# Moving the in-loop layernorm normalise and the softmax reciprocal spread from the Vector engine to GpSimd in the attention phase

A Trainium2 kernel in raw Bass, reviewed for correctness before it was run.

## The reference

~~~python
import numpy as np
import jax
import jax.numpy as jnp
def _softmax(x, axis=-1):
    return jax.nn.softmax(x, axis=axis)
def _gelu(x):
    return jax.nn.gelu(x, approximate=True)
def _silu(x):
    return jax.nn.silu(x)
def _sigmoid(x):
    return jax.nn.sigmoid(x)
def _layernorm(x, axis=-1, eps=1e-05):
    m = jnp.mean(x, axis=axis, keepdims=True)
    v = jnp.var(x, axis=axis, keepdims=True)
    return (x - m) / jnp.sqrt(v + eps)
def _scatter_add(tgt, idx, src, axis=0):
    return tgt.at[idx].add(src)
def _segment_sum(src, seg, n):
    return jax.ops.segment_sum(src, seg, n)
kernel_name = 'mk_macaron_d1_jaxref_r4_77af8a'
def setup_inputs(seed: int=0):
    np.random.seed(seed)
    _w = jnp.asarray
    def _L0_attn_setup():
        import jax, jax.numpy as jnp
        import numpy as np
        import math
        B, S, HID = (2, 1000, 256)
        H, W, STRIDE = (16, 128, 64)
        D = HID // H
        key = jax.random.key(seed)
        ks = jax.random.split(key, 10)
        std = 0.02
        inp = {'hidden_states': jax.random.normal(ks[0], (B, S, HID), dtype=jnp.float32), 'Wq': jax.random.normal(ks[1], (HID, HID), dtype=jnp.float32) * std, 'bq': jnp.zeros((HID,), dtype=jnp.float32), 'Wk': jax.random.normal(ks[2], (HID, HID), dtype=jnp.float32) * std, 'bk': jnp.zeros((HID,), dtype=jnp.float32), 'Wv': jax.random.normal(ks[3], (HID, HID), dtype=jnp.float32) * std, 'bv': jnp.zeros((HID,), dtype=jnp.float32), 'Wo': jax.random.normal(ks[4], (HID, HID), dtype=jnp.float32) * std, 'bo': jnp.zeros((HID,), dtype=jnp.float32), 'pos_bias': jax.random.normal(ks[5], (H, W, W), dtype=jnp.float32) * std}
        return inp
    _L0_attn_in = _L0_attn_setup()
    def _L0_ffn_setup():
        import jax, jax.numpy as jnp
        import numpy as np
        D_MODEL = 256
        FFN_DIM = 512
        NUM_EXPERTS = 8
        NUM_GROUPS = 4
        EXPERTS_PER_GROUP = NUM_EXPERTS // NUM_GROUPS
        TOP_K = 2
        GROUPS_TOP_K = 1
        EPS = 1e-09
        def _topk_normalized(scores, k):
            vals, idx = jax.lax.top_k(scores, k)
            vals = vals / (jnp.sum(vals, axis=-1, keepdims=True) + EPS)
            return (vals, idx)
        key = jax.random.key(seed)
        ks = jax.random.split(key, 6)
        B, S = (2, 256)
        x = jax.random.normal(ks[0], (B, S, D_MODEL), dtype=jnp.float32)
        sd = 0.02
        macro_w = jax.random.normal(ks[1], (D_MODEL, NUM_GROUPS), dtype=jnp.float32) * sd
        micro_w = jax.random.normal(ks[2], (NUM_GROUPS, D_MODEL, EXPERTS_PER_GROUP), dtype=jnp.float32) * sd
        gate_w = jax.random.normal(ks[3], (NUM_EXPERTS, D_MODEL, FFN_DIM), dtype=jnp.float32) * sd
        up_w = jax.random.normal(ks[4], (NUM_EXPERTS, D_MODEL, FFN_DIM), dtype=jnp.float32) * sd
        down_w = jax.random.normal(ks[5], (NUM_EXPERTS, FFN_DIM, D_MODEL), dtype=jnp.float32) * sd
        return {'x': x, 'macro_w': macro_w, 'micro_w': micro_w, 'gate_w': gate_w, 'up_w': up_w, 'down_w': down_w}
    _L0_ffn_in = _L0_ffn_setup()
    _d = {'L0_attn_hidden_states': _L0_attn_in['hidden_states'], 'L0_attn_Wq': _L0_attn_in['Wq'], 'L0_attn_bq': _L0_attn_in['bq'], 'L0_attn_Wk': _L0_attn_in['Wk'], 'L0_attn_bk': _L0_attn_in['bk'], 'L0_attn_Wv': _L0_attn_in['Wv'], 'L0_attn_bv': _L0_attn_in['bv'], 'L0_attn_Wo': _L0_attn_in['Wo'], 'L0_attn_bo': _L0_attn_in['bo'], 'L0_attn_pos_bias': _L0_attn_in['pos_bias'], 'L0_ffn_macro_w': _L0_ffn_in['macro_w'], 'L0_ffn_micro_w': _L0_ffn_in['micro_w'], 'L0_ffn_gate_w': _L0_ffn_in['gate_w'], 'L0_ffn_up_w': _L0_ffn_in['up_w'], 'L0_ffn_down_w': _L0_ffn_in['down_w']}
    _x0 = _d['L0_attn_hidden_states']
    _d['L0_attn_hidden_states'] = jax.random.normal(jax.random.fold_in(jax.random.key(seed), 1), (8, 512, 256), dtype=_x0.dtype)
    del _x0
    return _d
def reference(L0_attn_hidden_states, L0_attn_Wq, L0_attn_bq, L0_attn_Wk, L0_attn_bk, L0_attn_Wv, L0_attn_bv, L0_attn_Wo, L0_attn_bo, L0_attn_pos_bias, L0_ffn_macro_w, L0_ffn_micro_w, L0_ffn_gate_w, L0_ffn_up_w, L0_ffn_down_w):
    def _L0_attn_ref(hidden_states, Wq, bq, Wk, bk, Wv, bv, Wo, bo, pos_bias):
        import jax, jax.numpy as jnp
        import numpy as np
        import math
        B, S, HID = (2, 1000, 256)
        H, W, STRIDE = (16, 128, 64)
        D = HID // H
        Bb, Ss, Hid = hidden_states.shape
        scale = 1.0 / math.sqrt(D)
        def split_heads(x):
            return x.reshape(Bb, Ss, H, D).transpose(0, 2, 1, 3)
        q = split_heads(hidden_states @ Wq + bq)
        k = split_heads(hidden_states @ Wk + bk)
        v = split_heads(hidden_states @ Wv + bv)
        n_win = (Ss - W) // STRIDE + 1
        starts = jnp.arange(n_win) * STRIDE
        idx = starts[:, None] + jnp.arange(W)
        qw = q[:, :, idx]
        kw = k[:, :, idx]
        vw = v[:, :, idx]
        scores = jnp.einsum('bhnqd,bhnkd->bhnqk', qw, kw) * scale + pos_bias[None, :, None]
        probs = jax.nn.softmax(scores, axis=-1)
        ow = jnp.einsum('bhnqk,bhnkd->bhnqd', probs, vw)
        flat = idx.reshape(-1)
        merged = jnp.zeros((Bb, H, Ss, D), dtype=ow.dtype).at[:, :, flat].add(ow.reshape(Bb, H, -1, D))
        counts = jnp.zeros((Ss,), dtype=jnp.float32).at[flat].add(1.0)
        ls = Ss - W
        qt, kt, vt = (q[:, :, ls:], k[:, :, ls:], v[:, :, ls:])
        st = jnp.einsum('bhqd,bhkd->bhqk', qt, kt) * scale + pos_bias[None]
        ot = jnp.einsum('bhqk,bhkd->bhqd', jax.nn.softmax(st, axis=-1), vt)
        merged = merged.at[:, :, ls:].add(ot)
        counts = counts.at[ls:].add(1.0)
        merged = merged / jnp.clip(counts, 1.0, None)[None, None, :, None]
        ctx = merged.transpose(0, 2, 1, 3).reshape(Bb, Ss, Hid)
        return ctx @ Wo + bo
    def _L0_ffn_ref(x, macro_w, micro_w, gate_w, up_w, down_w):
        import jax, jax.numpy as jnp
        import numpy as np
        D_MODEL = 256
        FFN_DIM = 512
        NUM_EXPERTS = 8
        NUM_GROUPS = 4
        EXPERTS_PER_GROUP = NUM_EXPERTS // NUM_GROUPS
        TOP_K = 2
        GROUPS_TOP_K = 1
        EPS = 1e-09
        def _topk_normalized(scores, k):
            vals, idx = jax.lax.top_k(scores, k)
            vals = vals / (jnp.sum(vals, axis=-1, keepdims=True) + EPS)
            return (vals, idx)
        B, S, D = x.shape
        T = B * S
        xf = x.reshape(T, D)
        macro_scores = jax.nn.sigmoid(xf @ macro_w)
        mv, mi = _topk_normalized(macro_scores, GROUPS_TOP_K)
        macro_full = jnp.sum(jax.nn.one_hot(mi, NUM_GROUPS, dtype=xf.dtype) * mv[..., None], axis=1)
        micro_scores = jax.nn.sigmoid(jnp.einsum('td,gde->tge', xf, micro_w))
        uv, ui = _topk_normalized(micro_scores, TOP_K)
        micro_full = jnp.sum(jax.nn.one_hot(ui, EXPERTS_PER_GROUP, dtype=xf.dtype) * uv[..., None], axis=2)
        w = (macro_full[:, :, None] * micro_full).reshape(T, NUM_EXPERTS)
        gate = jax.nn.silu(jnp.einsum('td,edf->tef', xf, gate_w))
        up = jnp.einsum('td,edf->tef', xf, up_w)
        h = gate * up
        out = jnp.einsum('te,tef,efd->td', w, h, down_w)
        return out.reshape(B, S, D)
    x = L0_attn_hidden_states
    x = x + 0.5 * _L0_ffn_ref(_layernorm(x, axis=-1), L0_ffn_macro_w, L0_ffn_micro_w, L0_ffn_gate_w, L0_ffn_up_w, L0_ffn_down_w)
    x = x + _L0_attn_ref(_layernorm(x, axis=-1), L0_attn_Wq, L0_attn_bq, L0_attn_Wk, L0_attn_bk, L0_attn_Wv, L0_attn_bv, L0_attn_Wo, L0_attn_bo, L0_attn_pos_bias)
    x = x + 0.5 * _L0_ffn_ref(_layernorm(x, axis=-1), L0_ffn_macro_w, L0_ffn_micro_w, L0_ffn_gate_w, L0_ffn_up_w, L0_ffn_down_w)
    return x
_drawn_inputs = setup_inputs
def setup_inputs(seed=0):
    import zlib
    import numpy as np
    out = dict(_drawn_inputs(seed))
    spreads = {'L0_attn_bq': (0.0, 0.8),
     'L0_attn_bk': (0.0, 0.8),
     'L0_attn_bv': (0.0, 0.1),
     'L0_attn_bo': (0.0, 0.1)}
    factors = {'L0_attn_Wq': 8.0,
     'L0_attn_Wk': 8.0,
     'L0_attn_Wv': 6.928,
     'L0_attn_pos_bias': 8.0,
     'L0_ffn_macro_w': 3.918,
     'L0_ffn_micro_w': 8.0,
     'L0_ffn_gate_w': 3.431,
     'L0_ffn_up_w': 3.39,
     'L0_ffn_down_w': 3.387}
    for name, (base, spread) in spreads.items():
        noise = np.random.default_rng([zlib.crc32(name.encode()), seed]).standard_normal(out[name].shape)
        drawn = base * np.exp(spread * noise) if base else spread * noise
        out[name] = jnp.asarray(drawn.astype(out[name].dtype))
    for name, factor in factors.items():
        out[name] = (out[name] * factor).astype(out[name].dtype)
    return out
~~~

## The kernel before

This version passed the check below.

Parts that the change does not touch are left out, as marked.

~~~python
import concourse.bass as bass
from concourse import mybir
from contextlib import ExitStack
F32 = mybir.dt.float32
I32 = mybir.dt.int32
F16 = mybir.dt.float16
ALU = mybir.AluOpType
ACT = mybir.ActivationFunctionType
AX = mybir.AxisListType
P = 128
B, S, D = 8, 512, 256
T = B * S
NT = T // P
TB = S // P
DC = D // P
F = 512
FC = F // P
G, E = 4, 2
NEXP = G * E
NS = NT + G - 1
NR = G + NEXP
C_W, C_MEAN, C_RSTD, C_TOK, RW = D, D + 2, D + 3, D + 4, D + 5
CAP = T + P
SPARE = G * CAP
H, HD = 16, 16
W, STRIDE = 128, 64
NWIN = (S - W) // STRIDE + 1
HQ = 4
NQ = H // HQ
UNITS = NWIN * NQ
HS = 2 * HD
NB = 4
HC = P // HD
LN_EPS = 1e-5
TOPK_EPS = 1e-9
BIG = 3.0e38
CH = DC * F
NGU = 2 * NEXP
NMAT = NGU + NEXP
AHEAD = 2
X_SCALE = 2.0 ** 11
W_SCALE = 2.0 ** 14
H_SCALE = 2.0 ** 15 / (X_SCALE * W_SCALE * (2 * D) ** 2)
WMIN = 1e-12
EXPONENT = 0x7F800000
SCALE_STEPS = 7
LOOK = (4, 5)
SPLIT = (6, 7)
OPEN = 1
NORM_STEPS, ROUTE_STEPS, TABLE_STEPS = 3, 21, 18
CONSTS = 6 + 2 * G + 3 + 3
V_BANK = (6, 6, 7, 6)
NPROJ = 2 * DC + TB
ATTN_LOADS = 7
WO_LOADS = 9
APADS = 2
VPERM = 8
MASK_STEPS = 4
SHIFTS = 2
def macaron_kernel(nc, x_in, Wq, bq, Wk, bk, Wv, bv, Wo, bo, pos_bias, macro_w, micro_w, gate_w, up_w, down_w, out):
    ctx = ExitStack()
    with ctx:
        def sb(name, shape, dt=F32):
            return ctx.enter_context(nc.sbuf_tensor(name, shape, dt))
        def sem(name):
            return ctx.enter_context(nc.semaphore(name))
        sorted_rows = nc.dram_tensor("sorted_rows", [SPARE + P, RW], F32, kind="Internal").ap()
        saved = nc.dram_tensor("saved", [NGU, P, 2 * CH], F16, kind="Internal").ap()
        mid = nc.dram_tensor("mid", [T + (G + 1) * P, D], F32, kind="Internal").ap()
# ... lines 70 to 177 left out
        bank = [ctx.enter_context(nc.psum_tensor(f"bank{i}", [P, 512], F32)) for i in range(8)]
# ... lines 179 to 196 left out
        ht_psum, ht_high, ht_ready = sem("ht_psum"), sem("ht_high"), sem("ht_ready")
        d_done, y_ready, y_scattered, y_free = sem("d_done"), sem("y_ready"), sem("y_scattered"), sem("y_free")
        aw_loaded, apads_made, nbias_ready, qb_ready, icount_made = (
            sem("aw_loaded"), sem("apads_made"), sem("nbias_ready"), sem("qb_ready"), sem("icount_made"))
        xb_loaded, res_loaded = sem("xb_loaded"), sem("res_loaded")
        proj_done, k_ready, q_ready, v_ready = sem("proj_done"), sem("k_ready"), sem("q_ready"), sem("v_ready")
        mask_step, kb_ready, wv_ready, wo_loaded = sem("mask_step"), sem("kb_ready"), sem("wv_ready"), sem("wo_loaded")
        s_done, sb_ready, p_ready = sem("s_done"), sem("sb_ready"), sem("p_ready")
        pt_psum, pt_ready, pv_done = sem("pt_psum"), sem("pt_ready"), sem("pv_done")
        rinv_ready, rexp_ready, rb_done, vsum_ready, ct_ready = (
            sem("rinv_ready"), sem("rexp_ready"), sem("rb_done"), sem("vsum_ready"), sem("ct_ready"))
        va_shifted, res_biased = sem("va_shifted"), sem("res_biased")
        stage_free = sem("stage_free")
        ctx_zero, acc_done, o_done, res_ready = sem("ctx_zero"), sem("acc_done"), sem("o_done"), sem("res_ready")
        batch_open, unit_open, scatter_open = sem("batch_open"), sem("unit_open"), sem("scatter_open")
        def prep_use(b):
            return b * 2 + (B - 2) if type(b) is not int or b > 1 else B + b
        def route_use(b):
            return b * 2 + (B + 3) if type(b) is not int or b < B - 2 else 2 * B + b
        def flat(v):
            return v.rearrange("p a d -> p (a d)")
        SIDE = {2: ("stats0",),
                3: ("stats1",),
                5: ("norm0",),
                6: ("norm1", "o0"),
                7: ("o1", "add0"),
                8: ("o2", "add1"),
                9: ("o3", "add2"),
                10: ("add3",),
                11: ("turn_prep", "copy_prep", "r_stats0"),
                12: ("r_stats1",),
                13: ("k0", "copy_k0"),
                14: ("k1", "r_norm0", "copy_k1"),
                15: ("r_norm1",),
                17: ("turn_route",),
                18: ("copy_route",),
                20: ("logits", "q0", "copy_q0"),
                21: ("q1", "copy_q1"),
                22: ("choose0",),
                23: ("choose1", "v0"),
                24: ("rank", "copy_v0"),
                25: ("choose2", "v1"),
                26: ("choose3", "place", "copy_v1"),
                27: ("v2", "v3"),
                28: ("copy_v2",),
                29: ("copy_v3",)}
        SIDE_LAST = {6: ("o0",), 7: ("o1", "add0"), 8: ("o2", "add1"), 9: ("o3", "add2"), 10: ("add3",), 11: ("r_stats0",),
                     12: ("r_stats1",), 14: ("r_norm0",), 15: ("r_norm1",), 16: ("turn_route",), 17: ("copy_route",),
                     19: ("logits",), 20: ("choose0",), 21: ("choose1",), 22: ("rank", "choose2"),
                     23: ("choose3", "place")}
        PREP = ("stats0", "stats1", "norm0", "norm1", "turn_prep", "copy_prep", "k0", "k1", "copy_k0",
                "copy_k1", "q0", "q1", "copy_q0", "copy_q1", "v0", "v1", "v2", "v3",
                "copy_v0", "copy_v1", "copy_v2", "copy_v3")
        def steps(u, first_, last):
            return [s for s in (SIDE_LAST if last else SIDE).get(u, ()) if not (last if s in PREP else first_)]
        def ahead(b, u, last):
            if u + 2 < UNITS:
                return b, u + 2
            return None if last else (b + 1, u + 2 - UNITS)
        def two_by_two(eng, batch):
            batch(0, 0, True, False)
            with eng.Fori(1, B // 2) as i:
                batch(i * 2 - 1, 1, False, False)
                batch(i * 2, 0, False, False)
            batch(B - 1, 1, False, True)
        def head_at(q, i):
            return (i // 2) * HC + 2 * q + i % 2
        def slot_at(q, i):
            return (q // 2) * HC + 2 * i + q % 2
        def which(k):
            return 2 if k >= NGU else k % 2
        def beside(r):
            of = LOOK if r in LOOK else SPLIT
# ... lines 270 to 274 left out
        def _(sp):
            def load_x(r, par):
                sp.dma_start(rows_in(r, tiles)[:, :, 0:D], x_in[bass.ds(r, 1)].rearrange("a (t p) d -> p (a t) d", p=P)
                             if type(r) is not int else x_in[r].rearrange("(t p) d -> p t d", p=P)).then_inc(x_loaded[par], 16)
            load_x(0, 0)
            load_x(1, 1)
# ... lines 281 to 329 left out
            def load_wo():
                wo_rows = Wo.rearrange("(c m l e i) n -> c e l i m n", c=2, m=DC, l=2, e=2)
                for k in range(HC):
                    sp.dma_start(wo_s[k * HD:(k + 1) * HD], wo_rows[k // 4, (k // 2) % 2, k % 2]).then_inc(wo_loaded, 16)
                sp.dma_start(bo_s, bo.partition_broadcast(P)).then_inc(wo_loaded, 16)
            def rows_of(b):
# ... lines 336 to 338 left out
            def load_batch(b):
                sp.dma_start(xb, rows_of(b)).then_inc(xb_loaded, 16)
            def shift_values(b, par):
                sp.wait_ge(v_ready, b * TB + TB)
# ... lines 343 to 345 left out
            def batch(b, par, first_, last):
                if not first_:
                    sp.wait_ge(stage_free, b - 1 + OPEN)
                    sp.dma_start(stage[:, :, 0:D], rows_of(b - 1)).then_inc(res_loaded, 16)
                if not last:
                    sp.wait_ge(xa_ready, (prep_use(b + 1) + 1) * TB)
                    load_batch(b + 2)
                    shift_values(b + 1, 1 - par)
# ... lines 354 to 360 left out
            two_by_two(sp, batch)
            sp.wait_ge(stage_free, B - 1 + OPEN)
            sp.dma_start(stage[:, :, 0:D], rows_of(B - 1)).then_inc(res_loaded, 16)
            sp.wait_ge(acc_done, B * NWIN)
            per = NGU // G
            for g in range(G):
                if g == G - 1:
                    sp.wait_ge(res_ready, B * TB + OPEN)
                sp.dma_start(w16[:, g * per * 2 * CH:(g + 1) * per * 2 * CH].rearrange("p (k n) -> p k n", k=per),
                             saved[g * per:(g + 1) * per].rearrange("k p n -> p k n")).then_inc(w_reloaded, 16)
# ... lines 371 to 373 left out
        def _(pool):
# ... lines 375 to 389 left out
            pool.iota(pads_i[:, :, C_TOK], pattern=[[P, G + 1]], base=T, channel_multiplier=1).then_inc(const_made, 1)
            def power(k, src, dst):
                pool.wait_ge(var_ready, k + 1)
                pool.tensor_tensor(dst, src, mhalf[:], ALU.pow).then_inc(rstd_ready, 1)
            def scatter(r, k, rows, place_no, counted):
                pool.wait_ge(rstd_ready, k + 1)
                pool.wait_ge(pos_ready, r + 1)
                pool.sem_inc(scatter_open, 1)
# ... lines 398 to 405 left out
            def ffn(n, dst):
                def put(j):
                    pool.wait_ge(y_ready, j + (n * NS + 1) + OPEN)
                    pool.sem_inc(scatter_open, 1)
                    pool.indirect_dma_start(dst, bass.IndirectOffsetOnAxis(ap=yidx[:, 0:1], axis=0),
# ... lines 411 to 431 left out
            for n in range(NWIN):
                for half in range(2):
                    pool.wait_ge(*((icount_made, 2 * n + half) if n or half else (apads_made, APADS)))
                    pool.memset(inv_count[half * STRIDE:(half + 1) * STRIDE, n:n + 1],
                                (2.0 if n == NWIN - 1 else 1.0) / over[n + half]).then_inc(icount_made, 1)
            pool.wait_ge(icount_made, 2 * NWIN)
            pool.wait_ge(aw_loaded, 16 * ATTN_LOADS)
            wv_from = wv_in.rearrange("p (d c m l e i) -> p d c m e l i", d=DC, c=2, m=DC, l=2, e=2)
            wv_to = wv_s.rearrange("p d (m c e l i) -> p d m c e l i", m=DC, c=2, e=2, l=2)
            bv_from = bv_in.rearrange("p (c m l e i) -> p c m e l i", c=2, m=DC, l=2, e=2)
            bv_to = bv_s.rearrange("p (m c e l i) -> p m c e l i", m=DC, c=2, e=2, l=2)
            for m in range(DC):
                for c in range(2):
                    pool.tensor_copy(wv_to[:, :, m, c], wv_from[:, :, c, m]).then_inc(wv_ready, 1)
                    pool.tensor_copy(bv_to[:, m, c], bv_from[:, c, m]).then_inc(wv_ready, 1)
            pool.wait_ge(wo_loaded, 16 * WO_LOADS)
            def accumulate(b, par, n):
                pool.wait_ge(ct_ready, b * NWIN + (n + 1))
                pool.wait_ge(acc_done if n else ctx_zero, b * NWIN + n if n else b + 1)
                win = ctxt[par][:, :, n * STRIDE:n * STRIDE + W]
                pool.tensor_tensor(win, win, ct[:, (par + n) % 2], ALU.add).then_inc(acc_done, 1)
            def bias_residual(b):
                pool.wait_ge(res_loaded, (b + 1) * 16)
                pool.tensor_tensor(stage[:, :, 0:D], stage[:, :, 0:D],
                                   bo_s.unsqueeze(1).to_broadcast([P, TB, D]), ALU.add).then_inc(res_biased, 1)
            def batch(b, par, first_, last):
                if not last:
                    power(prep_use(b + 1), ln_t[:, 5, :], ln_t[:, 4, :])
                if not first_:
                    pool.wait_ge(o_done, (b - 1) * TB + OPEN)
                    pool.sem_inc(batch_open, 1)
                pool.memset(ctxt[par][:], 0.0).then_inc(ctx_zero, 1)
                if not first_:
                    accumulate(b - 1, 1 - par, NWIN - 1)
                    bias_residual(b - 1)
                for n in range(NWIN - 1):
                    accumulate(b, par, n)
                    if n == 1 and not first_:
                        power(route_use(b - 1), ln_t[:, 5, :], stage[:, :, C_RSTD])
                    if n == (3 if last else 4) and not first_:
                        scatter(b + (B - 1), route_use(b - 1), stage, B, scattered[1])
                if not first_:
                    pool.wait_ge(scattered[1], b * (16 * TB))
                    pool.sem_inc(stage_free, 1)
            two_by_two(pool, batch)
            bias_residual(B - 1)
            accumulate(B - 1, 1, NWIN - 1)
            power(route_use(B - 1), ln_t[:, 5, :], stage[:, :, C_RSTD])
            scatter(2 * B - 1, route_use(B - 1), stage, B, scattered[1])
            scatter_pads(1)
            ffn(1, out)
        @block.scalar
        def _(act):
            def high(k):
                if k >= AHEAD:
                    act.wait_ge(w_low, k - AHEAD + 1)
                i = which(k)
                nc.scalar.activation(w_part(k, 0), w32(k), ACT.Copy, scale=w_scale[:, i:i + 1]).then_inc(w_high, 1)
            def copy_xnt(k, dst=xnt):
                for c in range(DC):
                    act.wait_ge(xnt_psum, k * DC + (c + 1 + OPEN))
                    nc.scalar.copy(dst[:, c, :], bank[6 + c][:]).then_inc(xnt_ready, 1)
            def exp_logits(r, lg):
# ... lines 495 to 497 left out
            def ffn(n):
                t0 = n * NS
                def silu(j, e, first_=False):
                    act.wait_ge(gu_done, j * E + (t0 * E + e + 1))
                    if not first_:
                        act.wait_ge(h_ready, j * E + (t0 * E + e - 1))
                    nc.scalar.activation(sl[:, e], bank[2 * e][:], ACT.Silu, scale=back[:, 0:1]).then_inc(silu_done, 1)
                def high_xt(j):
                    act.wait_ge(xt_psum, j + (t0 + 1) + OPEN)
                    nc.scalar.activation(xt[:, 0], bank[7][:, 0:D].rearrange("p (c t) -> p c t", c=DC), ACT.Copy,
                                         scale=X_SCALE).then_inc(xt_high, 1)
# ... lines 509 to 546 left out
            act.wait_ge(aw_loaded, 16 * ATTN_LOADS)
            nc.scalar.mul(qkb[:, 2, :], qkb[:, 0, :], -1.0 / HD ** 0.5).then_inc(qb_ready, 1)
            act.wait_ge(qb_ready, 1)
            act.wait_ge(kb_ready, 2)
# ... lines 551 to 556 left out
            def copy_q(b, par, m):
                act.wait_ge(proj_done, b * NPROJ + (DC + m + 1))
                nc.scalar.activation(qt[par][:, m, :], bank[6 + m][:], ACT.Identity, bias=qkb[:, 2, m:m + 1],
                                     scale=-1.0 / HD ** 0.5).then_inc(q_ready, 1)
            def copy_values(b, par, n):
                act.wait_ge(pv_done, b * UNITS + (n + 1) * NQ)
# ... lines 563 to 604 left out
        def _(pe):
            for s in (xnt_psum, xt_psum, s_done, o_done):
                pe.sem_inc(s, OPEN)
            def transpose(dst, src):
                return nc.tensor.transpose(dst, src, ident[:])
            def turn_batch(k):
                pe.wait_ge(xa_ready, k * TB + TB)
                for c in range(DC):
                    for t in range(TB):
                        tr = transpose(bank[6 + c][:, t * P:(t + 1) * P], xa[:, t, c * P:(c + 1) * P])
                    tr.then_inc(xnt_psum, 1)
            def logits(r, k, lg, src=xnt):
                pe.wait_ge(xnt_ready, k * DC + DC)
                for t in range(TB):
# ... lines 619 to 622 left out
            def rank(r, rk):
                pe.wait_ge(oh_ready, r + 1)
                nc.tensor.matmul(rk[:, 0:TB * G], tri[:], oh[:].rearrange("p t g -> p (t g)"), start=True, stop=False)
                nc.tensor.matmul(rk[:, 0:TB * G], ones[:], seen[:, 0:TB].rearrange("p t g -> p (t g)"),
                                 start=False, stop=True).then_inc(rank_done, 1)
            def ffn(n, tot):
                t0 = n * NS
# ... lines 630 to 636 left out
                def parts(chunks):
                    return [(hl, hr, c) for hl, hr in ((0, 0), (0, 1), (1, 0)) for c in range(chunks)]
                def gate_up(j, g, e, first_=False):
                    pe.wait_ge(xt_ready, j + (t0 + 1))
                    if not first_:
# ... lines 642 to 648 left out
                def th(j, e):
                    pe.wait_ge(h_ready, j * E + (t0 * E + e + 1))
                    pe.wait_ge(ht_ready, j * E + (t0 * E + e - 1) + OPEN)
                    for f in range(FC):
                        tr = transpose(bank[4 + e][:, f * P:(f + 1) * P], hb[:, e, f * P:(f + 1) * P])
                    tr.then_inc(ht_psum, 1)
                def down(j, g, e):
                    pe.wait_ge(ht_ready, j * E + (t0 * E + e + 1) + OPEN)
                    if e == 0:
                        pe.wait_ge(y_ready, j + t0 + OPEN)
                    for i, (hh, hw, f) in enumerate(parts(FC)):
                        mm = nc.tensor.matmul(bank[6][:, 0:D], ht[:, e, hh, f * P:(f + 1) * P],
# ... lines 661 to 723 left out
            def project_v(b, t, ranked):
# ... lines 725 to 727 left out
                else:
                    pe.wait_ge(v_ready, b * TB + (1 if t == 1 else 2))
                if t == 2 and ranked is not None:
                    pe.wait_ge(pos_ready, ranked)
# ... lines 732 to 735 left out
            def project_out(b, par, t, ready=None):
# ... lines 737 to 740 left out
                if t >= 2:
                    pe.wait_ge(res_ready, b * TB + (t - 1) + OPEN)
                for c in range(DC):
                    mm = nc.tensor.matmul(bank[6 + t % 2][:, 0:D], ctxt[par][:, c, t * P:(t + 1) * P], wo_s[:, c, :],
                                          start=(c == 0), stop=(c == DC - 1))
                mm.then_inc(o_done, 1)
            def scores(b, par, u, taken):
# ... lines 748 to 754 left out
                for c in range(DC):
                    for q in (q0, q0 + 1):
# ... lines 757 to 759 left out
                        if c == DC - 1:
                            mm.then_inc(s_done, 1)
            def turn(b, u, early):
                if not early:
                    pe.wait_ge(pt_ready, b * UNITS + (u - 1))
# ... lines 765 to 783 left out
            def factors(b, par, n):
                pe.wait_ge(rexp_ready, b * NWIN + (n + 1))
                pe.wait_ge(vsum_ready, b * NWIN + (n + 1))
                for m in range(DC):
                    mm = nc.tensor.matmul(bank[4 + (par + n) % 2][:, (DC + m) * W:(DC + m + 1) * W],
                                          rexp[:, m * HC:(m + 1) * HC, :].rearrange("p h i -> p (h i)"), ident[:],
                                          start=True, stop=True)
                mm.then_inc(rb_done, 1)
            def batch(b, par, first_, last):
                for u in range(UNITS):
# ... lines 794 to 806 left out
                    for s in steps(u, first_, last):
                        if s == "turn_prep":
                            if not first_:
                                pe.wait_ge(res_ready, b * TB + OPEN)
                            turn_batch(prep_use(b + 1))
                        if s in ("k0", "k1"):
                            pe.wait_ge(xnt_ready, prep_use(b + 1) * DC + DC)
                            project(int(s[1]), wk_s)
                        if s in ("q0", "q1"):
                            m = int(s[1])
                            pe.wait_ge(k_ready, b * DC + (DC + m + 1))
                            if not first_:
                                if m == 0:
                                    pe.wait_ge(xnt_ready, route_use(b - 1) * DC + DC)
                                else:
                                    pe.wait_ge(ex_ready, b + B)
# ... lines 823 to 830 left out
                        if s == "turn_route":
                            pe.wait_ge(res_ready, b * TB + OPEN)
                            if not last:
                                pe.wait_ge(k_ready, b * DC + 2 * DC)
# ... lines 835 to 841 left out
            turn_batch(prep_use(0))
            pe.wait_ge(xnt_ready, prep_use(0) * DC + DC)
            for m in range(DC):
                project(m, wk_s)
# ... lines 846 to 856 left out
            for t in range(TB):
                project_out(B - 1, 1, t, (xnt_ready, route_use(B - 2) * DC + DC) if t < 2 else None)
            pe.wait_ge(res_ready, B * TB + OPEN)
            turn_batch(route_use(B - 1))
            logits(2 * B - 1, route_use(B - 1), bank[7], xnt_r)
# ... lines 862 to 864 left out
        def _(dve):
            for s in (ht_ready, y_ready, res_ready):
                dve.sem_inc(s, OPEN)
            class Chain:
                def __init__(self, name, start):
                    self.name, self.start, self.n = name, start, 0
                def __call__(self, ins):
                    self.n += 1
                    ins.then_inc(self.name, 1)
                    dve.wait_ge(self.name, self.start + self.n)
            def bc(v, axis, shape):
                return v.unsqueeze(axis).to_broadcast(shape)
            def whole(parts):
# ... lines 878 to 880 left out
                return said
            def norm_stats(k, src, mean):
                step = Chain(norm_step, k * NORM_STEPS)
                for t in range(TB):
                    if t == TB // 2:
                        yield
                    i = nc.vector.bn_stats(stats[:, t, :], src[:, t, 0:D])
                step(i)
                s, d, v, dd, _, var = (ln_t[:, n, :] for n in range(6))
                nc.vector.tensor_tensor(s, stats[:, :, 1], stats[:, :, 4], ALU.add)
                nc.vector.tensor_tensor(d, stats[:, :, 1], stats[:, :, 4], ALU.subtract)
                step(nc.vector.tensor_tensor(v, stats[:, :, 2], stats[:, :, 5], ALU.add))
                nc.vector.tensor_scalar(mean, s, 0.5, None, ALU.mult)
                nc.vector.scalar_tensor_tensor(out=dd, in0=d, scalar=0.25, in1=d, op0=ALU.mult, op1=ALU.mult)
                step(nc.vector.tensor_scalar(v, v, 1.0 / D, LN_EPS, ALU.mult, ALU.add))
                assert step.n == NORM_STEPS
                nc.vector.tensor_tensor(var, v, dd, ALU.add).then_inc(var_ready, 1)
            def normalise(k, src, mean, rstd, half=None):
                dve.wait_ge(rstd_ready, k + 1)
                dve.wait_ge(xnt_psum, k * DC + OPEN)
                for t in range(TB) if half is None else range(half * TB // 2, (half + 1) * TB // 2):
                    nc.vector.tensor_scalar(xa[:, t, :], src[:, t, 0:D], mean[:, t:t + 1], rstd[:, t:t + 1],
                                            ALU.subtract, ALU.mult).then_inc(xa_ready, 1)
            def stats_route(k, st, st_i, tile0):
                tok = token_no[:, bass.ds(tile0, TB)] if type(tile0) is not int else token_no[:, tile0:tile0 + TB]
                nc.vector.tensor_copy(st_i[:, :, C_TOK], tok)
                yield from norm_stats(k, st, st[:, :, C_MEAN])
            def norm_route(k, st, half=None):
                normalise(k, st, st[:, :, C_MEAN], st[:, :, C_RSTD], half)
            def choose(r, rows):
                step = Chain(route_step, r * ROUTE_STEPS)
                dve.wait_ge(ex_ready, r + 1)
                step(nc.vector.tensor_scalar(ex[:], ex[:], 1.0, None, ALU.add))
                step(nc.vector.reciprocal(sg[:], ex[:]))
                step(nc.vector.tensor_reduce(best[:], sg[:, :, 0:G], AX.X, ALU.max))
                step(nc.vector.tensor_tensor(eq[:], sg[:, :, 0:G], bc(best[:], 2, [P, TB, G]), ALU.is_ge))
                yield step
                step(nc.vector.tensor_tensor(eqw[:], eq[:], bc(gweight[:], 1, [P, TB, G]), ALU.mult))
                step(nc.vector.tensor_reduce(first[:], eqw[:], AX.X, ALU.max))
                nc.vector.tensor_tensor(oh[:], eqw[:], bc(first[:], 2, [P, TB, G]), ALU.is_equal)
                step(nc.vector.tensor_copy(seen[:, 0], seen[:, TB]))
                for t in range(TB):
                    i = nc.vector.tensor_tensor(seen[:, t + 1], seen[:, t], oh[:, t], ALU.add)
                    if t < TB - 1:
# ... lines 925 to 981 left out
            def ffn(n):
# ... lines 983 to 987 left out
                def norm_tile(j):
                    dve.wait_ge(xs_loaded, (j + (t0 + 1)) * 16)
                    dve.wait_ge(xt_psum, j + t0 + OPEN)
                    nc.vector.tensor_scalar(xn[:], of_tile(tiles, j, 0, D), of_tile(tiles, j, C_MEAN, C_MEAN + 1),
                                            of_tile(tiles, j, C_RSTD, C_RSTD + 1), ALU.subtract, ALU.mult).then_inc(xn_ready, 1)
                def product(j, e, first_=False):
                    dve.wait_ge(silu_done, j * E + (t0 * E + e + 1))
                    if not first_:
# ... lines 996 to 998 left out
                    nc.vector.scalar_tensor_tensor(out=hb[:, e], in0=bank[2 * e + 1][:], scalar=ew[:, e:e + 1],
                                                   in1=sl[:, e], op0=ALU.mult, op1=ALU.mult).then_inc(h_ready, 1)
                def expert_weights(j, first_=False):
                    if not first_:
                        dve.wait_ge(h_ready, j * E + t0 * E)
                    nc.vector.tensor_scalar(ew[:], of_tile(tiles, j, C_W, C_W + E), back[:, 1:2], None,
                                            ALU.mult).then_inc(ew_ready, 1)
                def low_xt(j):
                    dve.wait_ge(xt_high, j + (t0 + 1))
                    nc.vector.scalar_tensor_tensor(out=xt[:, 1], in0=bank[7][:, 0:D].rearrange("p (c t) -> p c t", c=DC),
                                                   scalar=X_SCALE, in1=xt[:, 0], op0=ALU.mult,
                                                   op1=ALU.subtract).then_inc(xt_ready, 1)
                def low_ht(j, e):
                    dve.wait_ge(ht_high, j * E + (t0 * E + e + 1))
                    nc.vector.tensor_tensor(ht[:, e, 1], bank[4 + e][:], ht[:, e, 0], ALU.subtract).then_inc(ht_ready, 1)
                def finish(j):
                    dve.wait_ge(d_done, j + (t0 + 1))
                    dve.wait_ge(y_free, j + t0 + OPEN)
                    nc.vector.tensor_copy(yidx[:], of_tile(tiles_i, j, C_TOK, C_TOK + 1))
                    nc.vector.scalar_tensor_tensor(out=yt[:], in0=bank[6][:, 0:D], scalar=back[:, 2:3], in1=of_tile(tiles, j, 0, D),
# ... lines 1019 to 1070 left out
            def low(k):
                dve.wait_ge(w_high, k + 1)
                i = which(k)
                nc.vector.scalar_tensor_tensor(out=w_part(k, 1), in0=w32(k), scalar=w_scale[:, i:i + 1],
                                               in1=w_part(k, 0), op0=ALU.mult, op1=ALU.subtract).then_inc(w_low, 1)
            def route(r, x_count, between=None):
                now, later = beside(r) if between else ((), ())
# ... lines 1078 to 1102 left out
            ffn(0)
            dve.wait_ge(y_ready, NS + OPEN)
            mask = Chain(mask_step, 0)
            mask(nc.vector.tensor_single_scalar(kbits.bitcast(I32), token_no[:, 0:1], 4, ALU.arith_shift_right))
# ... lines 1107 to 1119 left out
            def copy_v(b, par, t):
# ... lines 1121 to 1124 left out
                nc.vector.tensor_tensor(dst, pairs(bank[V_BANK[t]][:, 0:D]), pairs(bv_s), ALU.add).then_inc(v_ready, 1)
            def biased(b, u, early=False):
                dve.wait_ge(s_done, b * UNITS + (u + 1) + OPEN)
                if not early:
                    dve.wait_ge(p_ready, b * UNITS + (u - NB + 1))
                dve.sem_inc(unit_open, 1)
                for h in range(HQ):
                    i = nc.vector.tensor_tensor_reduce(out=sbias[:, u % NB, h], in0=bank[u % 2][:, h * W:(h + 1) * W],
                                                       in1=nbias[:, head_at(u % NQ, h)], scale=1.0, scalar=BIG,
                                                       op0=ALU.add, op1=ALU.min, accum_out=nmax[:, u % NB, h:h + 1])
                    if h % 2 == 1:
                        i.then_inc(sb_ready, 1)
            def copy_pt(b, u, early):
                dve.wait_ge(pt_psum, b * UNITS + (u + 1))
                if not early:
                    dve.wait_ge(pv_done, b * UNITS + (u - 1))
                nc.vector.tensor_copy(pt_s[:, u % 2], bank[2 + u % 2][:]).then_inc(pt_ready, 1)
            def inverse(b, par, n, early=False):
                dve.wait_ge(p_ready, b * UNITS + (n + 1) * NQ)
                nc.vector.reciprocal(rinv, rsum[:, (par + n) % 2]).then_inc(rinv_ready, 1)
                dve.wait_ge(rinv_ready, b * NWIN + (n + 1))
                if not early:
                    dve.wait_ge(rb_done, b * NWIN + n)
                nc.vector.tensor_scalar(rexp[:], bc(rinv, 2, [P, H, HD]), inv_count[:, n:n + 1], None,
                                        ALU.mult).then_inc(rexp_ready, 1)
            def weigh(b, par, n, early=False):
                dve.wait_ge(rb_done, b * NWIN + (n + 1))
                dve.wait_ge(vsum_ready, b * NWIN + (n + 1))
                if not early:
                    dve.wait_ge(acc_done, b * NWIN + (n - 1))
                nc.vector.tensor_tensor(ct[:, (par + n) % 2], bank[4 + (par + n) % 2][:, DC * W:2 * DC * W].rearrange("p (c k) -> p c k", c=DC),
                                        vsum.rearrange("p (c k) -> p c k", c=DC), ALU.mult).then_inc(ct_ready, 1)
            def add_residual(b, t):
                dve.wait_ge(res_biased, b + 1)
                dve.wait_ge(o_done, b * TB + (t + 1) + OPEN)
                nc.vector.tensor_tensor(stage[:, t, 0:D], bank[6 + t % 2][:, 0:D], stage[:, t, 0:D],
                                        ALU.add).then_inc(res_ready, 1)
            def batch(b, par, first_, last):
                step = None
                for u in range(UNITS):
                    if u % 2 == 0 and ahead(b, u, last):
                        b2, u2 = ahead(b, u, last)
                        biased(b2, u2, first_ and 2 <= u2 < NB)
                        biased(b2, u2 + 1, first_ and 2 <= u2 < NB)
                    copy_pt(b, u, first_ and u < 2)
                    n = u // NQ - 1
                    if u % NQ == 3:
                        inverse(b, par, n + 1, first_ and n + 1 == 0)
                    if u % NQ == 2:
                        if n >= 0:
                            weigh(b, par, n, first_ and n < 2)
                        elif not first_:
                            weigh(b - 1, 1 - par, NWIN - 1)
                    for s in steps(u + 2, first_, last):
                        if s == "stats0":
                            dve.wait_ge(xb_loaded, (b + 2) * 16)
                            norm = norm_stats(prep_use(b + 1), xb, mean_b[:])
                            next(norm)
                        if s == "r_stats0":
                            dve.wait_ge(res_ready, b * TB + OPEN)
                            r_norm = stats_route(route_use(b - 1), stage, stage_i, (b - 1) * TB)
                            next(r_norm)
                        if s == "stats1":
                            next(norm, None)
                        if s == "r_stats1":
                            next(r_norm, None)
                        if s in ("norm0", "norm1"):
                            normalise(prep_use(b + 1), xb, mean_b[:], ln_t[:, 4, :], int(s[-1]))
                        if s in ("r_norm0", "r_norm1"):
                            norm_route(route_use(b - 1), stage, int(s[-1]))
                        if s in ("copy_v0", "copy_v1", "copy_v2", "copy_v3"):
                            copy_v(b + 1, 1 - par, int(s[-1]))
                        if s in ("add0", "add1", "add2", "add3"):
                            add_residual(b - 1, int(s[-1]))
                        if s == "choose0":
                            parts = choose(b + (B - 1), stage)
                        if s in ("choose0", "choose1", "choose2", "choose3"):
                            step = next(parts)
                        if s == "place":
                            find_place(b + (B - 1), B, bank[7], step)
            for t in range(TB):
                copy_v(0, 0, t)
            biased(0, 0, True)
            biased(0, 1, True)
            two_by_two(dve, batch)
            weigh(B - 1, 1, NWIN - 1)
            for t in range(TB):
                add_residual(B - 1, t)
            dve.wait_ge(res_ready, B * TB + OPEN)
            whole(stats_route(route_use(B - 1), stage, stage_i, (B - 1) * TB))
            norm_route(route_use(B - 1), stage)
# ... lines 1216 to 1219 left out
_INS = ['L0_attn_hidden_states', 'L0_attn_Wq', 'L0_attn_bq', 'L0_attn_Wk', 'L0_attn_bk', 'L0_attn_Wv', 'L0_attn_bv',
        'L0_attn_Wo', 'L0_attn_bo', 'L0_attn_pos_bias', 'L0_ffn_macro_w', 'L0_ffn_micro_w', 'L0_ffn_gate_w',
        'L0_ffn_up_w', 'L0_ffn_down_w']
def kernel(**inputs):
# ... lines 1224 to 1229 left out
    for name in _INS:
        a = _np.ascontiguousarray(inputs[name])
        arrays[f"in_{name}"] = a
        args.append(nc.dram_tensor(f"in_{name}", a.shape, _mybir.dt.from_np(a.dtype), kind="ExternalInput").ap())
    args.append(nc.dram_tensor("out_0", (T + (G + 1) * P, D), F32, kind="ExternalOutput").ap())
# ... lines 1235 to 1238 left out
~~~

## The change

The attention loop keeps the Vector engine busy with bias, transpose copies, weighting and routing. This version takes two elementwise jobs off it: expanding `rinv` into `rexp`, and the four-tile normalise for the next batch and for routing. GpSimd runs them as `spread` and `normalise`, placed beside the `accumulate` and `power` calls it already makes. The Vector engine keeps the reciprocal, and new waits protect `rinv`, `rexp` and `xa` across the two engines.

~~~diff
--- before.py
+++ after.py
@@ -208,27 +208,26 @@
         va_shifted, res_biased = sem("va_shifted"), sem("res_biased")
         stage_free = sem("stage_free")
         ctx_zero, acc_done, o_done, res_ready = sem("ctx_zero"), sem("acc_done"), sem("o_done"), sem("res_ready")
         batch_open, unit_open, scatter_open = sem("batch_open"), sem("unit_open"), sem("scatter_open")
+        spread_open, norm_open = sem("spread_open"), sem("norm_open")
         def prep_use(b):
             return b * 2 + (B - 2) if type(b) is not int or b > 1 else B + b
         def route_use(b):
             return b * 2 + (B + 3) if type(b) is not int or b < B - 2 else 2 * B + b
         def flat(v):
             return v.rearrange("p a d -> p (a d)")
         SIDE = {2: ("stats0",),
                 3: ("stats1",),
-                5: ("norm0",),
-                6: ("norm1", "o0"),
+                6: ("o0",),
                 7: ("o1", "add0"),
                 8: ("o2", "add1"),
                 9: ("o3", "add2"),
                 10: ("add3",),
                 11: ("turn_prep", "copy_prep", "r_stats0"),
                 12: ("r_stats1",),
                 13: ("k0", "copy_k0"),
-                14: ("k1", "r_norm0", "copy_k1"),
-                15: ("r_norm1",),
+                14: ("k1", "copy_k1"),
                 17: ("turn_route",),
                 18: ("copy_route",),
                 20: ("logits", "q0", "copy_q0"),
                 21: ("q1", "copy_q1"),
@@ -240,12 +239,12 @@
                 27: ("v2", "v3"),
                 28: ("copy_v2",),
                 29: ("copy_v3",)}
         SIDE_LAST = {6: ("o0",), 7: ("o1", "add0"), 8: ("o2", "add1"), 9: ("o3", "add2"), 10: ("add3",), 11: ("r_stats0",),
-                     12: ("r_stats1",), 14: ("r_norm0",), 15: ("r_norm1",), 16: ("turn_route",), 17: ("copy_route",),
+                     12: ("r_stats1",), 16: ("turn_route",), 17: ("copy_route",),
                      19: ("logits",), 20: ("choose0",), 21: ("choose1",), 22: ("rank", "choose2"),
                      23: ("choose3", "place")}
-        PREP = ("stats0", "stats1", "norm0", "norm1", "turn_prep", "copy_prep", "k0", "k1", "copy_k0",
+        PREP = ("stats0", "stats1", "turn_prep", "copy_prep", "k0", "k1", "copy_k0",
                 "copy_k1", "q0", "q1", "copy_q0", "copy_q1", "v0", "v1", "v2", "v3",
                 "copy_v0", "copy_v1", "copy_v2", "copy_v3")
         def steps(u, first_, last):
             return [s for s in (SIDE_LAST if last else SIDE).get(u, ()) if not (last if s in PREP else first_)]
@@ -449,32 +448,52 @@
                 pool.wait_ge(ct_ready, b * NWIN + (n + 1))
                 pool.wait_ge(acc_done if n else ctx_zero, b * NWIN + n if n else b + 1)
                 win = ctxt[par][:, :, n * STRIDE:n * STRIDE + W]
                 pool.tensor_tensor(win, win, ct[:, (par + n) % 2], ALU.add).then_inc(acc_done, 1)
+            def spread(b, n, early=False):
+                pool.wait_ge(rinv_ready, b * NWIN + (n + 1))
+                if not early:
+                    pool.wait_ge(rb_done, b * NWIN + n)
+                pool.sem_inc(spread_open, 1)
+                pool.tensor_scalar(rexp[:], rinv.unsqueeze(2).to_broadcast([P, H, HD]), inv_count[:, n:n + 1], None,
+                                   ALU.mult).then_inc(rexp_ready, 1)
+            def normalise(k, src, mean, rstd):
+                pool.wait_ge(rstd_ready, k + 1)
+                pool.wait_ge(xnt_psum, k * DC + OPEN)
+                pool.sem_inc(norm_open, 1)
+                for t in range(TB):
+                    pool.tensor_scalar(xa[:, t, :], src[:, t, 0:D], mean[:, t:t + 1], rstd[:, t:t + 1],
+                                       ALU.subtract, ALU.mult).then_inc(xa_ready, 1)
             def bias_residual(b):
                 pool.wait_ge(res_loaded, (b + 1) * 16)
                 pool.tensor_tensor(stage[:, :, 0:D], stage[:, :, 0:D],
                                    bo_s.unsqueeze(1).to_broadcast([P, TB, D]), ALU.add).then_inc(res_biased, 1)
             def batch(b, par, first_, last):
+                if not first_:
+                    spread(b - 1, NWIN - 1)
                 if not last:
                     power(prep_use(b + 1), ln_t[:, 5, :], ln_t[:, 4, :])
+                    normalise(prep_use(b + 1), xb, mean_b[:], ln_t[:, 4, :])
                 if not first_:
                     pool.wait_ge(o_done, (b - 1) * TB + OPEN)
                     pool.sem_inc(batch_open, 1)
                 pool.memset(ctxt[par][:], 0.0).then_inc(ctx_zero, 1)
                 if not first_:
                     accumulate(b - 1, 1 - par, NWIN - 1)
                     bias_residual(b - 1)
                 for n in range(NWIN - 1):
+                    spread(b, n, first_ and n == 0)
                     accumulate(b, par, n)
                     if n == 1 and not first_:
                         power(route_use(b - 1), ln_t[:, 5, :], stage[:, :, C_RSTD])
+                        normalise(route_use(b - 1), stage, stage[:, :, C_MEAN], stage[:, :, C_RSTD])
                     if n == (3 if last else 4) and not first_:
                         scatter(b + (B - 1), route_use(b - 1), stage, B, scattered[1])
                 if not first_:
                     pool.wait_ge(scattered[1], b * (16 * TB))
                     pool.sem_inc(stage_free, 1)
             two_by_two(pool, batch)
+            spread(B - 1, NWIN - 1)
             bias_residual(B - 1)
             accumulate(B - 1, 1, NWIN - 1)
             power(route_use(B - 1), ln_t[:, 5, :], stage[:, :, C_RSTD])
             scatter(2 * B - 1, route_use(B - 1), stage, B, scattered[1])
@@ -894,20 +913,20 @@
                 nc.vector.scalar_tensor_tensor(out=dd, in0=d, scalar=0.25, in1=d, op0=ALU.mult, op1=ALU.mult)
                 step(nc.vector.tensor_scalar(v, v, 1.0 / D, LN_EPS, ALU.mult, ALU.add))
                 assert step.n == NORM_STEPS
                 nc.vector.tensor_tensor(var, v, dd, ALU.add).then_inc(var_ready, 1)
-            def normalise(k, src, mean, rstd, half=None):
+            def normalise(k, src, mean, rstd):
                 dve.wait_ge(rstd_ready, k + 1)
                 dve.wait_ge(xnt_psum, k * DC + OPEN)
-                for t in range(TB) if half is None else range(half * TB // 2, (half + 1) * TB // 2):
+                for t in range(TB):
                     nc.vector.tensor_scalar(xa[:, t, :], src[:, t, 0:D], mean[:, t:t + 1], rstd[:, t:t + 1],
                                             ALU.subtract, ALU.mult).then_inc(xa_ready, 1)
             def stats_route(k, st, st_i, tile0):
                 tok = token_no[:, bass.ds(tile0, TB)] if type(tile0) is not int else token_no[:, tile0:tile0 + TB]
                 nc.vector.tensor_copy(st_i[:, :, C_TOK], tok)
                 yield from norm_stats(k, st, st[:, :, C_MEAN])
-            def norm_route(k, st, half=None):
-                normalise(k, st, st[:, :, C_MEAN], st[:, :, C_RSTD], half)
+            def norm_route(k, st):
+                normalise(k, st, st[:, :, C_MEAN], st[:, :, C_RSTD])
             def choose(r, rows):
                 step = Chain(route_step, r * ROUTE_STEPS)
                 dve.wait_ge(ex_ready, r + 1)
                 step(nc.vector.tensor_scalar(ex[:], ex[:], 1.0, None, ALU.add))
@@ -1140,14 +1159,11 @@
                     dve.wait_ge(pv_done, b * UNITS + (u - 1))
                 nc.vector.tensor_copy(pt_s[:, u % 2], bank[2 + u % 2][:]).then_inc(pt_ready, 1)
             def inverse(b, par, n, early=False):
                 dve.wait_ge(p_ready, b * UNITS + (n + 1) * NQ)
+                if not early:
+                    dve.wait_ge(rexp_ready, b * NWIN + n)
                 nc.vector.reciprocal(rinv, rsum[:, (par + n) % 2]).then_inc(rinv_ready, 1)
-                dve.wait_ge(rinv_ready, b * NWIN + (n + 1))
-                if not early:
-                    dve.wait_ge(rb_done, b * NWIN + n)
-                nc.vector.tensor_scalar(rexp[:], bc(rinv, 2, [P, H, HD]), inv_count[:, n:n + 1], None,
-                                        ALU.mult).then_inc(rexp_ready, 1)
             def weigh(b, par, n, early=False):
                 dve.wait_ge(rb_done, b * NWIN + (n + 1))
                 dve.wait_ge(vsum_ready, b * NWIN + (n + 1))
                 if not early:
@@ -1187,12 +1203,8 @@
                         if s == "stats1":
                             next(norm, None)
                         if s == "r_stats1":
                             next(r_norm, None)
-                        if s in ("norm0", "norm1"):
-                            normalise(prep_use(b + 1), xb, mean_b[:], ln_t[:, 4, :], int(s[-1]))
-                        if s in ("r_norm0", "r_norm1"):
-                            norm_route(route_use(b - 1), stage, int(s[-1]))
                         if s in ("copy_v0", "copy_v1", "copy_v2", "copy_v3"):
                             copy_v(b + 1, 1 - par, int(s[-1]))
                         if s in ("add0", "add1", "add2", "add3"):
                             add_residual(b - 1, int(s[-1]))
~~~

## The check

The check is the build for the chip, then a run in the instruction-level simulator with its race detector on. The run must end, and the outputs must be finite and agree with the reference within bounds. The ways it can end:

A. it passes
B. a data race: two accesses to the same memory (SBUF, PSUM or DRAM) that nothing orders, a PSUM bank conflict among them
C. a semaphore race: a wait that different increments can meet, or an increment or clear that is not ordered with a wait and can change what the wait sees
D. deadlock or hang: instructions wait on each other for ever, whether the build finds the cycle, the simulator stops, or the run times out
E. NaN or inf turns up in an output or on the way
F. wrong values: finite, but they differ from the reference by more than the check allows
G. a read of memory that was never written or still holds another tile's data, or an access out of bounds
H. the build refuses the kernel: no space, an operand or instruction that the hardware rules do not allow, or a check of the builder such as low-precision accumulation
I. the chip stops the program with an error

## The review, before the run

**`rinv`, `rexp`.** `rinv` has one buffer. The reciprocal now waits `rexp_ready, b * NWIN + n`, so the previous `spread` has finished reading. `spread` waits `rinv_ready, b * NWIN + (n + 1)` for its input and `rb_done, b * NWIN + n` before overwriting `rexp`, which `factors` reads. Each semaphore gets 7 increments per batch, 56 in all. The skipped waits cover only b=0, n=0. Safe.

**`xa`, `xa_ready`.** The uses k run 8, 9, 10, … 23 in order. DVE makes k≤8 and k=23; GpSimd makes 9..22. Each writer first waits `xnt_psum, k * DC + OPEN`. PE reaches that value only after passing the previous `xa_ready` wait, so the two engines' increments are ordered. Four per use is unchanged.

**`mean_b`, `xb`.** SP reloads `xb` after `xa_ready` reaches `(prep_use(b + 1) + 1) * TB`, and DVE's next statistics wait `xb_loaded`. GpSimd's reads are therefore finished. Safe.

**`ln_t[:, 5, :]`.** DVE no longer waits `rstd_ready` in the loop. Its route statistics follow `add_residual`, which waits `res_biased`, issued on GpSimd after `power(prep)`. The next prep statistics follow a `weigh` that depends on a later `spread`. Safe.

**`stage`.** The route normalise reads it before the scatter. `pos_ready` transitively requires `turn_route`, hence `xa_ready`, so the later SP reload cannot overtake.

**Legality and numerics.** All operands moved to GpSimd are SBUF fp32, and no PSUM is touched. `power` to `normalise` on GpSimd is guarded by `rstd_ready`, and `inv_count` by `icount_made`. The arithmetic is the same. Two more semaphores are a small cost.

**Progress of the in-order GpSimd queue.** This deserves the least trust. PE's `factors` now needs `rexp_ready` from GpSimd, and GpSimd also blocks in `scatter` on `pos_ready, r + 1`.

- Batch start: `spread(b-1, 6)` comes first, then `power` waits for DVE iteration 1. No cycle.
- n=1: the route `normalise` waits for `turn_prep` at PE iteration 11. `spread(b, 2)` is needed only from PE iteration 12. No cycle.
- Ordinary batches: `scatter` follows `accumulate(b, 4)` and holds back `spread(b, 5)`. `place` has label 26, so DVE runs it at iteration 24, fed by `rank` at PE iteration 24. `factors(b, 5)` belongs to PE iterations 24 to 27, so it is safe if issued at 25 or later.
- Last batch: `scatter` follows `accumulate(b, 3)` and holds back `spread(b, 4)`. `place` has label 23, DVE iteration 21, and needs `rank_done` from `rank` at PE iteration 22. Window 4 ends at unit 19, and its `weigh` is at DVE iteration 22. `factors(b, 4)` therefore sits somewhere in PE iterations 20 to 23.

If that call is at PE iteration 21, or at 22 ahead of `for s in steps(...)`, a closed cycle forms. PE waits `rexp_ready` for window 4. GpSimd has not reached `spread(7, 4)` because `scatter` waits `pos_ready`. DVE is in `place` waiting for `rank`. PE cannot issue `rank` because it is stopped at `factors`.

The old code could not do this, since DVE made `rexp` at iteration 19, before `place`. Only a call at iteration 23, or after the steps of 22, escapes. The PE lines holding the call are left out. The space before the step loop fits scores, turn, values and factors, so `factors` most likely precedes the steps. Residue 1 or 2 is the natural pairing with `weigh` at `u % NQ == 2`; residue 3 is possible.

Nothing in the change moves `scatter` behind the next `spread`, so nothing visible closes this suspicion. Batches 0 to 6 would run and the last would stop.

Chances: A 0.38, B 0.04, C 0.02, D 0.51, E 0.01, F 0.01, G 0.01, H 0.02, I 0.00.

Forecast: D.

## The result

The version deadlocked.

~~~text
DeadlockException: Deadlock detected!
simulate(): machine quiescent with 17 timeline(s) still parked — deadlock:
  core 0 I-1030: parked on SemWait { wait: SyncWait { sync_type: semaphore, id: 118, ant_name: Some("pos_ready"), wait_mode: sem_ge_imm, wait_value: Some(15), wait_reg: None }, receive_overhead_ns: 8 }
  core 0 I-2624: parked on DeviceAcquire { device: Engine { engine: Activation, component: WAIT_STAGE }, role: OTHER, parts: DeviceParts { mask: 65535, mode: 0 } }
  core 0 I-2624: parked on SemWait { wait: SyncWait { sync_type: semaphore, id: 166, ant_name: Some("sb_ready"), wait_mode: sem_ge_imm, wait_value: Some(441), wait_reg: None }, receive_overhead_ns: 8 }
  core 0 I-2625: parked on DeviceAcquire { device: Engine { engine: Activation, component: WAIT_STAGE }, role: OTHER, parts: DeviceParts { mask: 65535, mode: 0 } }
  core 0 I-2627: parked on DeviceAcquire { device: Engine { engine: Activation, component: WAIT_STAGE }, role: OTHER, parts: DeviceParts { mask: 65535, mode: 0 } }
  core 0 I-2628: parked on DeviceAcquire { device: Engine { engine: Activation, component: WAIT_STAGE }, role: OTHER, parts: DeviceParts { mask: 65535, mode: 0 } }
  core 0 I-2630: parked on DeviceAcquire { device: Engine { engine: Activation, component: WAIT_STAGE }, role: OTHER, parts: DeviceParts { mask: 65535, mode: 0 } }
  core 0 I-336: parked on SemWait { wait: SyncWait { sync_type: semaphore, id: 178, ant_name: Some("stage_free"), wait_mode: sem_ge_imm, wait_value: Some(8), wait_reg: None }, receive_overhead_ns: 0 }
  core 0 I-5916: parked on SemWait { wait: SyncWait { sync_type: semaphore, id: 172, ant_name: Some("rexp_ready"), wait_mode: sem_ge_imm, wait_value: Some(54), wait_reg: None }, receive_overhead_ns: 12 }
  core 0 I-9752: parked on SemWait { wait: SyncWait { sync_type: semaphore, id: 117, ant_name: Some("rank_done"), wait_mode: sem_ge_imm, wait_value: Some(15), wait_reg: None }, receive_overhead_ns: 7 }
  core 0 I-9754: parked on DeviceAcquire { device: Engine { engine: DVE, component: WAIT_STAGE }, role: OTHER, parts: DeviceParts { mask: 65535, mode: 0 } }
  core 0 I-9756: parked on DeviceAcquire { device: Engine { engine: DVE, component: WAIT_STAGE }, role: OTHER, parts: DeviceParts { mask: 65535, mode: 0 } }
  core 0 I-9758: parked on DeviceAcquire { device: Engine { engine: DVE, component: WAIT_STAGE }, role: OTHER, parts: DeviceParts { mask: 65535, mode: 0 } }
  core 0 I-9760: parked on DeviceAcquire { device: Engine { engine: DVE, component: WAIT_STAGE }, role: OTHER, parts: DeviceParts { mask: 65535, mode: 0 } }
[cut]
~~~

## The repair

A later version passed the same check. Against the failing version:

~~~diff
--- before.py
+++ after.py
@@ -480,19 +480,19 @@
                 if not first_:
                     accumulate(b - 1, 1 - par, NWIN - 1)
                     bias_residual(b - 1)
                 for n in range(NWIN - 1):
                     spread(b, n, first_ and n == 0)
                     accumulate(b, par, n)
                     if n == 1 and not first_:
                         power(route_use(b - 1), ln_t[:, 5, :], stage[:, :, C_RSTD])
                         normalise(route_use(b - 1), stage, stage[:, :, C_MEAN], stage[:, :, C_RSTD])
-                    if n == (3 if last else 4) and not first_:
+                    if n == (4 if last else 5) and not first_:
                         scatter(b + (B - 1), route_use(b - 1), stage, B, scattered[1])
                 if not first_:
                     pool.wait_ge(scattered[1], b * (16 * TB))
                     pool.sem_inc(stage_free, 1)
             two_by_two(pool, batch)
             spread(B - 1, NWIN - 1)
             bias_residual(B - 1)
             accumulate(B - 1, 1, NWIN - 1)
             power(route_use(B - 1), ln_t[:, 5, :], stage[:, :, C_RSTD])
~~~

## Why

The fault is the place of `scatter` in GpSimd's in-order stream. The change put `spread(b, n, first_ and n == 0)` at the head of each window, but left `scatter` at `if n == (3 if last else 4) and not first_:`. In the last batch `scatter` therefore stands after `accumulate(7, 1, 3)` and before `spread(7, 4)`.

The numbers use NWIN = 7, UNITS = 28, NQ = 4 and B = 8.

- `pos_ready` 15: `scatter` waits `pos_ready, r + 1` with r = `b + (B - 1)`. Hence r = 14 and b = 7, the last batch. This is GpSimd.
- `rexp_ready` 54: `factors` waits `b * NWIN + (n + 1)`, and 7 * 7 + 5 = 54, so this is window 4 of batch 7, on PE. The other waiter with that value is `inverse(7, 1, 5)` on DVE. It belongs to DVE unit 23 and is not yet reached.
- `rank_done` 15: `rank` increments once per route, so this is route 14. DVE runs `place` through `steps(u + 2, ...)`. Label 23 in `SIDE_LAST` is therefore DVE unit 21.
- `sb_ready` 441: each unit gives two increments, and 7 * 28 * 2 + 24 * 2 + 1 = 441. The Activation engine wants the first half of unit 24, which DVE issues at unit 22. That agrees with DVE being stopped at unit 21.
- `stage_free` 8 is SP's wait after the loop, `B - 1 + OPEN`. It follows from the stop and is not part of the cycle.

In code order, the cycle is this:

- GpSimd: the `pos_ready` wait in `scatter`, then `spread(7, 4)`, which raises `rexp_ready` to 54.
- PE: the `rexp_ready` wait in `factors(7, 1, 4)`, then `rank` for route 14 (label 22, PE unit 22).
- DVE: `place` at unit 21 waits for `rank_done`. Since `scatter` waits on `pos_ready` for its places, that is the count `place` must bring to 15.

GpSimd waits for DVE, DVE for PE, and PE for GpSimd. Each engine holds what the next needs behind its own wait.

The input of `spread(7, 4)` was already available. `inverse(7, 1, 4)` runs at DVE unit 19, before `place`. In the old code that same step also wrote `rexp`, so a GpSimd stopped in `scatter` held back nothing that PE needed before `rank`.

Routes 8 to 13 belong to batches 1 to 6, and they passed. There `scatter` holds back `spread(b, 5)` while `rank` is at PE unit 24, and their passing shows that PE reaches `rank` before it needs window 5. In the last batch the window held back is one earlier, which is four units, but `SIDE_LAST` moves `rank` only two units earlier, so PE needs window 4 before it reaches `rank`.

The repair's one line moves `scatter` one window later. Its `4 if last` arm is the cure. `spread(7, 4)` now precedes `scatter`, so `factors(7, 1, 4)` completes, `rank` is issued, `place` finishes, and the `pos_ready` wait can be met. This removes the cycle rather than silencing the check, and the later version passed.

The `else 5` arm gives the ordinary batches the same extra window. The failing run does not show that it was needed. A repair with only the last arm changed was not run.

The exact unit of the `factors` call is not settled. The stop shows that it precedes `rank` in PE order.

## On a chip

The kernel would hang on a chip too, because the cycle follows from in-order engine streams and semaphore counts in the code and not from timing. The Trainium skill's page "Debugging Trainium Hangs" names an unsatisfiable set of semaphore waits as a cause of kernel hangs; a chip run itself was not run.

## The review in hindsight

The review chose D and named the cycle that the run produced. The deciding step was asking what an in-order GpSimd holds back while `scatter` waits: "`scatter` follows `accumulate(b, 3)` and holds back `spread(b, 4)`". It then placed `place` at DVE unit 21 and `rank` at PE unit 22, and compared both with the need for window 4. The counts in the message, 15, 54 and 15, match that chain. Its claim that batches 0 to 6 run and the last stops also held.

One small slip is real. The list of units that close the cycle names 21 and 22, although a call at unit 20, which it also allowed, would come before `rank` as well; its later sentence on which calls escape does count unit 20 as closing the cycle. The passed batches narrow this afterwards. A call ahead of the steps at unit 20 would put window 5 ahead of `rank` at unit 24 in ordinary batches, and those did not stop.

## What to carry to other kernels

When work moves to another engine, list every wait that already stands ahead of its new place in that engine's in-order stream, and follow each wait back to its producer. If that producer needs the moved result, directly or through a third engine, the program stops. Repeat the count for every variant of the schedule: here the ordinary batches ran, and only the last batch, with its own step table and scatter position, closed the cycle.
